# A change to a kernel

A Trainium2 kernel in Tile for eight cores. Each change is traced through the code before it is run; then its result is given, and at the end why.

## The inputs

From the reference program:

~~~python
kernel_name = 'mk_xattn_ffn_d1_seqx_r2_9a55a3'
~~~

The reference program's inputs, by name, type and shape, before any split over the cores:

~~~text
x: bfloat16 [2, 2048, 512]
ctx_1024: bfloat16 [2, 77, 512]
L0_xattn_Wq: bfloat16 [512, 512]
L0_xattn_bq: bfloat16 [512]
L0_xattn_Wk: bfloat16 [512, 512]
L0_xattn_bk: bfloat16 [512]
L0_xattn_Wv: bfloat16 [512, 512]
L0_xattn_bv: bfloat16 [512]
L0_xattn_Wo: bfloat16 [512, 512]
L0_xattn_bo: bfloat16 [512]
L0_ffn_Wg: bfloat16 [512, 2048]
L0_ffn_bg: bfloat16 [2048]
L0_ffn_Wu: bfloat16 [512, 2048]
L0_ffn_bu: bfloat16 [2048]
L0_ffn_Wd: bfloat16 [2048, 512]
L0_ffn_bd: bfloat16 [512]
L0_ffn_Wq: bfloat16 [512, 512]
L0_ffn_keys: bfloat16 [4, 64, 2, 64]
L0_ffn_down_embed: bfloat16 [2048, 512]
L0_ffn_up_embed: bfloat16 [2048, 512]
~~~

## The kernel

This version passes the check below.

~~~python
from contextlib import ExitStack
import concourse.bass as bass
from concourse import mybir
BF = mybir.dt.bfloat16
F32 = mybir.dt.float32
I32 = mybir.dt.int32
U32 = mybir.dt.uint32
ALU = mybir.AluOpType
ACTF = mybir.ActivationFunctionType
AX = mybir.AxisListType
H = 16
E = 32
S = 77
D = 512
NT = 4
SCALE = E ** -0.5
def input_shard_spec():
    return {
        "x": ("core_a", ("core_b", "hbm"), None),
        "ctx_1024": ("core_a", None, None),
    }
def kernel(tc, ins, outs):
    nc = tc.nc
    out = outs[0]
    pe, dve, act, pool, sp = nc.tensor, nc.vector, nc.scalar, nc.gpsimd, nc.sync
    with ExitStack() as st:
        cst = st.enter_context(tc.tile_pool(name="cst", bufs=1))
        wk = st.enter_context(tc.tile_pool(name="wk", bufs=2))
        est = ExitStack()
        ear = est.enter_context(tc.tile_pool(name="ear", bufs=1))
        ps2 = st.enter_context(tc.tile_pool(name="ps2", bufs=2, space=bass.MemoryType.PSUM))
        ps1 = st.enter_context(tc.tile_pool(name="ps1", bufs=4, space=bass.MemoryType.PSUM))
        def w2():
            return ps2.tile([128, 2, 512], F32, name="w2", tag="w2")
        def w1(dt=F32):
            return ps1.tile([128, 512 if dt == F32 else 1024], dt, name="w1", tag="w1")
        act.preload_act_table_set("natural_log_exp_and_others")
        x_sb = ear.tile([128, NT, D], BF, name="x_sb")
        for T in range(NT):
            sp.dma_start(out=x_sb[:, T, :], in_=ins["x"][0, T * 128:T * 128 + 128, :])
        def load_w(eng, key, kc, n, name, pool_=cst, tag=None, bufs=1, parts=1):
            t = pool_.tile([128, kc, n], BF, name=name, tag=tag or name, bufs=bufs)
            src = ins[key][:, :].rearrange("(c p) n -> p c n", p=128)
            if parts > 1 and kc == 4:
                m = n // parts
                for i in range(parts):
                    eng.dma_start(out=t[:, :, i * m:i * m + m], in_=src[:, :, i * m:i * m + m])
            elif parts > 1:
                m = kc // parts
                for i in range(parts):
                    eng.dma_start(out=t[:, i * m:i * m + m, :], in_=src[:, i * m:i * m + m, :])
            else:
                eng.dma_start(out=t[:], in_=src)
            return t
        ctx_sb = ear.tile([S, D], BF, name="ctx_sb")
        act.dma_start(out=ctx_sb[:], in_=ins["ctx_1024"][0, :, :])
        bias_n = ear.tile([40, 128], BF, name="bias_n")
        for i, (key, n) in enumerate([("L0_xattn_bq", 4), ("L0_xattn_bk", 4), ("L0_ffn_bg", 16), ("L0_ffn_bu", 16)]):
            o = [0, 4, 8, 24][i]
            act.dma_start(out=bias_n[o:o + n, :], in_=ins[key][:].rearrange("(c p) -> c p", p=128))
        ident = cst.tile([128, 128], BF, name="ident")
        dve.memset(ident[:], 1.0)
        pool.affine_select(out=ident[:], in_=ident[:], pattern=[[-1, 128]], compare_op=ALU.is_equal,
                           fill=0.0, base=0, channel_multiplier=1)
        kbd = ear.tile([128, 4, 4, S], BF, name="kbd")
        dve.memset(kbd[:], 0.0)
        vaug = ear.tile([S, H, E + 1], BF, name="vaug")
        dve.memset(vaug[:, :, E:E + 1], 1.0)
        gbd = ear.tile([128, 4, 128], BF, name="gbd")
        dve.memset(gbd[:], 0.0)
        eps = cst.tile([128, 1], F32, name="eps")
        dve.memset(eps[:], 1e-5)
        sel = ear.tile([16, H, S], BF, name="sel")
        pool.tensor_copy(sel[:], ident[0:16, 0:16].unsqueeze(2).to_broadcast([16, H, S]))
        wk_n = load_w(sp, "L0_xattn_Wk", 4, D, "wk_n", ear, "nat", 4)
        wq_n = load_w(sp, "L0_xattn_Wq", 4, D, "wq_n", ear, "nat", 4)
        wv_n = load_w(sp, "L0_xattn_Wv", 4, D, "wv_n", ear, "nat", 4)
        wo_n = load_w(sp, "L0_xattn_Wo", 4, D, "wo_n", ear, "nat", 4)
        bo_b = ear.tile([128, D], BF, name="bo_b")
        pool.dma_start(out=bo_b[:], in_=ins["L0_xattn_bo"][:].partition_broadcast(128))
        bv_b = ear.tile([S, D], BF, name="bv_b")
        pool.dma_start(out=bv_b[:], in_=ins["L0_xattn_bv"][:].partition_broadcast(S))
        keys_n = ear.tile([64, 2, 4, 64], BF, name="keys_n")
        for p in range(2):
            pool.dma_start(out=keys_n[:, p], in_=ins["L0_ffn_keys"][:, :, p, :].rearrange("h k n -> k h n"))
        bd_b = ear.tile([128, D], BF, name="bd_b")
        pool.dma_start(out=bd_b[:], in_=ins["L0_ffn_bd"][:].partition_broadcast(128))
        wf_n = load_w(sp, "L0_ffn_Wq", 4, D, "wf_n", ear, "nat", 4)
        wg = load_w(sp, "L0_ffn_Wg", 4, 2048, "wg", parts=2)
        wu = load_w(sp, "L0_ffn_Wu", 4, 2048, "wu", parts=2)
        dn_n = load_w(sp, "L0_ffn_down_embed", 16, D, "dn_n", cst, "hs", parts=2)
        wd = load_w(sp, "L0_ffn_Wd", 16, D, "wd")
        up = load_w(sp, "L0_ffn_up_embed", 16, D, "up")
        iota_f = wk.tile([128, 128], F32, name="iota_f", bufs=1)
        pool.iota(iota_f[:], pattern=[[1, 128]], base=0, channel_multiplier=0, allow_small_or_imprecise_dtypes=True)
        iota_b = cst.tile([128, 128], BF, name="iota_b")
        pool.tensor_copy(iota_b[:], iota_f[:])
        def ln(src, dst):
            stt = wk.tile([128, 6], F32, name="bn6")
            dve.bn_stats(stt[:], src)
            mv = wk.tile([128, 2], F32, name="bn2")
            dve.bn_aggr(mv[:], stt[:])
            lnv = wk.tile([128, 1], F32, name="lnv")
            act.activation(lnv[:], mv[:, 1:2], ACTF.Ln, bias=eps[:], scale=1.0)
            rstd = wk.tile([128, 1], F32, name="rstd")
            act.activation(rstd[:], lnv[:], ACTF.Exp, scale=-0.5)
            dve.tensor_scalar(dst, src, mv[:, 0:1], rstd[:], op0=ALU.subtract, op1=ALU.mult)
        xn = ear.tile([128, NT, D], BF, name="xn", tag="xa")
        xnT = ear.tile([128, 4, 512], BF, name="xnT")
        def transpose_tile(src, dst, copy):
            pt = w1(BF)
            for dc in range(4):
                pe.transpose(pt[:, dc * 128:dc * 128 + 128], src[:, dc * 128:dc * 128 + 128], ident[:])
            copy(dst, pt[:, 0:512].rearrange("p (c t) -> p c t", c=4))
        def transpose_w(src, name, copy2):
            dst = ear.tile([128, 4, 512], BF, name=name, tag="natT", bufs=4)
            for dc in range(4):
                pt = w1(BF)
                for oc in range(4):
                    pe.transpose(pt[:, oc * 128:oc * 128 + 128], src[:, oc, dc * 128:dc * 128 + 128], ident[:])
                copy2[dc % 2](dst[:, dc, :], pt[:, 0:512])
            return dst
        vc, ac_ = dve.tensor_copy, act.copy
        for T in range(NT):
            ln(x_sb[:, T, :], xn[:, T, :])
        bias_p = w1(BF)
        pe.transpose(bias_p[:, 0:40], bias_n[:], ident[0:40, 0:40])
        bias = cst.tile([128, 40], F32, name="bias")
        ac_(bias[:], bias_p[:, 0:40])
        ctxT = ear.tile([128, 4, S], BF, name="ctxT")
        pt = w1(BF)
        for dc in range(4):
            pe.transpose(pt[:, dc * 128:dc * 128 + S], ctx_sb[:, dc * 128:dc * 128 + 128], ident[0:S, 0:S])
        ac_(ctxT[:], pt[:, 0:512].rearrange("p (c t) -> p c t", c=4)[:, :, 0:S])
        for T in range(NT):
            transpose_tile(xn[:, T, :], xnT[:, :, T * 128:T * 128 + 128], ac_)
        wkT = transpose_w(wk_n, "wkT", (ac_, ac_))
        for oc in range(4):
            pk = w1()
            for dc in range(4):
                pe.matmul(pk[:, 0:S], wkT[:, dc, oc * 128:oc * 128 + 128], ctxT[:, dc, :], start=dc == 0, stop=dc == 3)
            for g in range(4):
                o, i, b = (kbd[32 * g:32 * g + 32, oc, g, :], pk[32 * g:32 * g + 32, 0:S],
                           bias[32 * g:32 * g + 32, 4 + oc:5 + oc])
                if g % 2:
                    dve.tensor_scalar(o, i, b, None, op0=ALU.add)
                else:
                    act.activation(o, i, ACTF.Identity, bias=b, scale=1.0)
        wqT = transpose_w(wq_n, "wqT", (ac_, vc))
        qT = ear.tile([128, 4, 512], BF, name="qT")
        for oc in range(4):
            pq = w1()
            for dc in range(4):
                pe.matmul(pq[:], wqT[:, dc, oc * 128:oc * 128 + 128], xnT[:, dc, :], start=dc == 0, stop=dc == 3)
            if oc % 2:
                act.activation(qT[:, oc, :], pq[:], ACTF.Identity, bias=bias[:, oc:oc + 1], scale=1.0)
            else:
                dve.tensor_scalar(qT[:, oc, :], pq[:], bias[:, oc:oc + 1], None, op0=ALU.add)
        x1 = cst.tile([128, NT, D], F32, name="x1")
        for T in range(NT):
            pool.tensor_tensor(x1[:, T, :], x_sb[:, T, :], bo_b[:], op=ALU.add)
        hT = cst.tile([128, 4, 512], BF, name="hT")
        hb = ear.tile([128, NT, D], BF, name="hb")
        at = ear.tile([128, NT, D], BF, name="at", tag="xa")
        nm = ear.tile([128, NT, H], BF, name="nm")
        wvT = woT = None
        for hf in range(2):
            c0 = hf * 256
            pn = w1(BF)
            for T in (2 * hf, 2 * hf + 1):
                for half in range(2):
                    pm = w2()
                    for j in range(2):
                        oc = 2 * half + j
                        pe.matmul(pm[:, j, 0:4 * S], qT[:, oc, T * 128:T * 128 + 128],
                                  kbd[:, oc, :, :], start=True, stop=True)
                    dve.tensor_reduce(nm[:, T, 8 * half:8 * half + 8].rearrange("p (a b) -> p a b", a=2),
                                      pm[:, :, 0:4 * S].rearrange("p j (g s) -> p j g s", g=4),
                                      axis=AX.X, op=ALU.max, negate=True)
                pe.transpose(pn[0:16, (T % 2) * 128:(T % 2) * 128 + 128], nm[:, T, :], ident[:])
            nmT = ear.tile([16, 256], BF, name="nmT", bufs=2)
            dve.tensor_copy(nmT[:], pn[0:16, 0:256])
            if hf == 0:
                wvT = transpose_w(wv_n, "wvT", (ac_, vc))
                pv = w1()
                for dc in range(4):
                    pe.matmul(pv[0:S, :], ctxT[:, dc, :], wvT[:, dc, :], start=dc == 0, stop=dc == 3)
                dve.tensor_tensor(vaug[:, :, 0:E], pv[0:S, :].rearrange("p (h e) -> p h e", h=H),
                                  bv_b[:].rearrange("p (h e) -> p h e", h=H), op=ALU.add)
            PT = ear.tile([S, H, 256], BF, name="PT", bufs=2)
            for oc in range(4):
                pp = w2()
                ppv = pp[0:S].rearrange("p j (a t) -> p (j a) t", a=2)
                for g in range(4):
                    h = 4 * oc + g
                    pe.matmul(ppv[:, g, :], kbd[:, oc, g, :], qT[:, oc, c0:c0 + 256], start=True, stop=False)
                    pe.matmul(ppv[:, g, :], sel[:, h, :], nmT[:], start=False, stop=True)
                act.activation(PT[:, 4 * oc:4 * oc + 4, :], ppv, ACTF.Exp, scale=SCALE)
            if hf == 0:
                woT = transpose_w(wo_n, "woT", (ac_, vc))
            for T in (2 * hf, 2 * hf + 1):
                po = w2()
                for h in range(H):
                    pe.matmul(po[:, h // 8, (h % 8) * 33:(h % 8) * 33 + 33], PT[:, h, (T % 2) * 128:(T % 2) * 128 + 128],
                              vaug[:, h, :], start=True, stop=True)
                pov = po[:, :, 0:264].rearrange("p j (h e) -> p j h e", h=8)
                rs = wk.tile([128, 2, 8, 1], F32, name="rs")
                dve.reciprocal(rs[:], pov[:, :, :, 32:33])
                for j in range(2):
                    dve.tensor_tensor(at[:, T, j * 256:j * 256 + 256].rearrange("p (h e) -> p h e", h=8),
                                      pov[:, j, :, 0:32], rs[:, j].to_broadcast([128, 8, 32]), op=ALU.mult)
                atT = ear.tile([128, 4, 128], BF, name="atT", bufs=2)
                transpose_tile(at[:, T, :], atT[:], ac_)
                px = w1()
                for oc in range(4):
                    pe.matmul(px[:], atT[:, oc, :], woT[:, oc, :], start=oc == 0, stop=oc == 3)
                dve.tensor_tensor(x1[:, T, :], px[:], x1[:, T, :], op=ALU.add)
                ln(x1[:, T, :], hb[:, T, :])
                transpose_tile(hb[:, T, :], hT[:, :, T * 128:T * 128 + 128], ac_)
                pool.tensor_tensor(x1[:, T, :], x1[:, T, :], bd_b[:], op=ALU.add)
        wfT = transpose_w(wf_n, "wfT", (ac_, ac_))
        pkk = w1(BF)
        for p in range(2):
            for hp in range(2):
                c = p * 2 + hp
                pe.transpose(pkk[:, c * 64:c * 64 + 64], keys_n[:, p, 2 * hp:2 * hp + 2, :].rearrange("k h n -> k (h n)"),
                             ident[0:64, 0:64])
        for j in range(2):
            ac_(gbd[64 * j:64 * j + 64, :, 64 * j:64 * j + 64],
                pkk[64 * j:64 * j + 64, 0:256].rearrange("p (c k) -> p c k", c=4))
        G = cst.tile([128, 4, 512], BF, name="G")
        for dc in range(4):
            pg = w1()
            for c in range(4):
                pe.matmul(pg[:, c * 128:c * 128 + 128], wfT[:, c, dc * 128:dc * 128 + 128], gbd[:, c, :],
                          start=True, stop=True)
            ac_(G[:, dc, :], pg[:])
        est.close()
        lat = st.enter_context(tc.tile_pool(name="lat", bufs=1, reuse_waits="tile"))
        Rt = []
        for i in range(2):
            r = lat.tile([128, 32, 4, 16], BF, name=f"R{i}")
            pool.memset(r[:], 0.0)
            Rt.append(r)
        CT = lat.tile([128, 16, 512], BF, name="CT")
        def topk(T, v8, i8, s8, k8):
            t = T % 2
            psim = w1()
            for dc in range(4):
                pe.matmul(psim[:], hT[:, dc, T * 128:T * 128 + 128], G[:, dc, :], start=dc == 0, stop=dc == 3)
            sim = wk.tile([128, 512], F32, name="sim")
            ac_(sim[:], psim[:])
            for j in range(8):
                dve.max(v8[:, t, j, :], sim[:, j * 64:j * 64 + 64])
                dve.max_index(i8[:, t, j, :], v8[:, t, j, :], sim[:, j * 64:j * 64 + 64])
            alls = wk.tile([128, 4, 8, 8], F32, name="alls")
            dve.tensor_tensor(alls[:], v8[:, t, 0:4, :].unsqueeze(3).to_broadcast([128, 4, 8, 8]),
                              v8[:, t, 4:8, :].unsqueeze(2).to_broadcast([128, 4, 8, 8]), op=ALU.add)
            for h in range(4):
                a64 = alls[:, h].rearrange("p a b -> p (a b)")
                dve.max(s8[:, t, h, :], a64)
                dve.max_index(k8[:, t, h, :], s8[:, t, h, :], a64)
        def picks(v8, i8, s8, k8):
            NH = 8
            N = NH * 8
            tmp = lambda shape, dt, name: lat.tile(shape, dt, name=name, bufs=1)
            s8f = s8[:].rearrange("p t h k -> p (t h) k")
            e8 = tmp([128, NH, 8], F32, "e8")
            dve.tensor_tensor(e8[:], s8f, s8f[:, :, 0:1].to_broadcast([128, NH, 8]), op=ALU.subtract)
            act.activation(e8[:], e8[:], ACTF.Exp)
            z8 = tmp([128, NH, 1], F32, "z8")
            dve.tensor_reduce(z8[:, :, 0], e8[:], axis=AX.X, op=ALU.add)
            dve.reciprocal(z8[:], z8[:])
            w8 = tmp([128, N], F32, "w8")
            dve.tensor_tensor(w8[:].rearrange("p (n k) -> p n k", k=8), e8[:], z8[:].to_broadcast([128, NH, 8]),
                              op=ALU.mult)
            i8f = tmp([128, 2, 8, 8], BF, "i8f")
            dve.tensor_copy(i8f[:], i8[:])
            gat = []
            for half in range(2):
                ai = tmp([128, N], U32, f"ai{half}")
                k8f = k8[:].rearrange("p t h k -> p (t h k)")
                if half == 0:
                    dve.tensor_scalar(ai[:], k8f, 3, None, op0=ALU.logical_shift_right)
                else:
                    dve.tensor_scalar(ai[:], k8f, 7, None, op0=ALU.bitwise_and)
                af = tmp([128, N], BF, f"af{half}")
                dve.tensor_copy(af[:], ai[:])
                oh = tmp([128, N, 8], BF, f"oh{half}")
                dve.tensor_tensor(oh[:], af[:].unsqueeze(2).to_broadcast([128, N, 8]),
                                  iota_b[:, 0:8].unsqueeze(1).to_broadcast([128, N, 8]), op=ALU.is_equal)
                for t in range(2):
                    o = oh[:, t * 32:t * 32 + 32, :].rearrange("p (h k) a -> p h k a", h=4)
                    dve.tensor_tensor(o, o, i8f[:, t, 4 * half:4 * half + 4, :].unsqueeze(2).to_broadcast([128, 4, 8, 8]),
                                      op=ALU.mult)
                g = tmp([128, N], F32, f"g{half}")
                dve.tensor_reduce(g[:], oh[:], axis=AX.X, op=ALU.add)
                gat.append(g)
            idx = tmp([128, N], F32, "idx")
            dve.scalar_tensor_tensor(idx[:], gat[0][:], 64.0, gat[1][:], op0=ALU.mult, op1=ALU.add)
            idi = tmp([128, N], I32, "idi")
            dve.tensor_scalar(idi[:], idx[:], 2047.0, None, op0=ALU.min)
            idT = tmp([128, N], I32, "idT")
            dve.transpose(idT[:], idi[:])
            wT = tmp([128, N], F32, "wT")
            dve.transpose(wT[:], w8[:])
            vi = tmp([128, N], I32, "vi")
            dve.tensor_scalar(vi[:], idT[:], 127, None, op0=ALU.bitwise_and)
            ci = tmp([128, N], I32, "ci")
            dve.tensor_scalar(ci[:], idT[:], 7, None, op0=ALU.logical_shift_right)
            v2 = lat.tile([128, N, 2], BF, name="v2", bufs=2)
            dve.tensor_copy(v2[:], vi[:].unsqueeze(2).to_broadcast([128, N, 2]))
            c2 = lat.tile([128, N, 2], BF, name="c2", bufs=2)
            dve.tensor_copy(c2[:], ci[:].unsqueeze(2).to_broadcast([128, N, 2]))
            wb = lat.tile([128, N], BF, name="wb", bufs=2)
            dve.tensor_copy(wb[:], wT[:])
            return v2, c2, wb
        def onehots(T, v2, c2, wb):
            t = T % 2
            L = lat.tile([128, 32, 64, 2], BF, name="L", bufs=2)
            dve.tensor_tensor(L[:], iota_b[:].rearrange("p (v o) -> p v o", o=2).unsqueeze(1).to_broadcast([128, 32, 64, 2]),
                              v2[:, t * 32:t * 32 + 32, :].unsqueeze(2).to_broadcast([128, 32, 64, 2]), op=ALU.is_equal)
            oc = wk.tile([128, 32, 8, 2], BF, name="oc")
            dve.tensor_tensor(oc[:], iota_b[:, 0:16].rearrange("p (v o) -> p v o", o=2).unsqueeze(1).to_broadcast([128, 32, 8, 2]),
                              c2[:, t * 32:t * 32 + 32, :].unsqueeze(2).to_broadcast([128, 32, 8, 2]), op=ALU.is_equal)
            R = Rt[T % 2]
            for q in range(4):
                p0 = 32 * q
                pool.tensor_tensor(R[p0:p0 + 32, :, q, :], oc[p0:p0 + 32].rearrange("p g a o -> p g (a o)"),
                                   wb[p0:p0 + 32, t * 32:t * 32 + 32].unsqueeze(2).to_broadcast([32, 32, 16]), op=ALU.mult)
            return L, R
        def combine(T, L, R):
            for half in range(2):
                pc = w2()
                pcv = pc[:].rearrange("p a (g u) -> p (a g) u", u=64)
                for gg in range(16):
                    g = half * 16 + gg
                    pe.matmul(pcv[:, gg, :], L[:, g].rearrange("p v o -> p (v o)"), R[:, g].rearrange("p q c -> p (q c)"),
                              start=True, stop=True)
                pr = pcv.rearrange("p g (q c) -> p q c g", q=4)
                for q in range(4):
                    t0 = T * 128 + q * 32 + half * 16
                    act.copy(CT[:, :, t0:t0 + 16], pr[:, q])
        def route(hf):
            v8 = lat.tile([128, 2, 8, 8], F32, name="v8", bufs=2)
            i8 = lat.tile([128, 2, 8, 8], U32, name="i8", bufs=2)
            s8 = lat.tile([128, 2, 4, 8], F32, name="s8", bufs=2)
            k8 = lat.tile([128, 2, 4, 8], U32, name="k8", bufs=2)
            for T in (2 * hf, 2 * hf + 1):
                topk(T, v8, i8, s8, k8)
            return picks(v8, i8, s8, k8)
        pk0 = route(0)
        pk1 = route(1)
        hm = lat.tile([128, 16, 512], BF, name="hm")
        dnT = cst.tile([128, 4, 2048], BF, name="dnT")
        def mlp(f):
            pp = w2()
            for j, w in enumerate((wg, wu)):
                for dc in range(4):
                    pe.matmul(pp[:, j, :], w[:, dc, f * 128:f * 128 + 128], hT[:, dc, :], start=dc == 0, stop=dc == 3)
            sg = wk.tile([128, 512], BF, name="sg")
            act.activation(sg[:], pp[:, 0, :], ACTF.Silu, bias=bias[:, 8 + f:9 + f], scale=1.0)
            dve.scalar_tensor_tensor(hm[:, f, :], pp[:, 1, :], bias[:, 24 + f:25 + f], sg[:], op0=ALU.add, op1=ALU.mult)
        def down_t(c):
            pt = w1(BF)
            for dc in range(4):
                pe.transpose(pt[:, dc * 128:dc * 128 + 128], dn_n[:, c, dc * 128:dc * 128 + 128], ident[:])
            ac_(dnT[:, :, c * 128:c * 128 + 128], pt[:, 0:512].rearrange("p (c t) -> p c t", c=4))
        for f in range(16):
            mlp(f)
            down_t(f)
            if f == 4:
                lr = [onehots(0, *pk0), onehots(1, *pk0)]
            if f == 8:
                combine(0, *lr[0])
            if f == 10:
                combine(1, *lr[1])
                lr += [onehots(2, *pk1), onehots(3, *pk1)]
        combine(2, *lr[2])
        combine(3, *lr[3])
        hs = cst.tile([128, 16, 512], BF, name="hs", tag="hs")
        for c in range(0, 16, 2):
            pp = w2()
            for j in range(2):
                for dc in range(4):
                    pe.matmul(pp[:, j, :], dnT[:, dc, (c + j) * 128:(c + j) * 128 + 128], hT[:, dc, :],
                              start=dc == 0, stop=dc == 3)
            act.activation(hs[:, c:c + 2, :], pp[:], ACTF.Silu)
            dve.tensor_tensor(hs[:, c:c + 2, :], hs[:, c:c + 2, :], CT[:, c:c + 2, :], op=ALU.mult)
        y = lat.tile([128, NT, D], BF, name="y")
        ev = [cst.tile([128, 2, 8, D], BF, name="evA", tag="wg"), cst.tile([128, 2, 8, D], BF, name="evB", tag="wu")]
        ov = out[:, :, :].flatten_outer_dims().rearrange("(r t p) d -> p r t d", r=8, p=128)
        with tc.collective(replica_groups=[list(range(8))], shared_outs=[ev[0][:], ev[1][:]], sems=NT) as cc:
            for T in range(NT):
                py = w1()
                n = 0
                for a, w in ((hm, wd), (hs, up)):
                    for f in range(16):
                        pe.matmul(py[:], a[:, f, T * 128:T * 128 + 128], w[:, f, :], start=n == 0, stop=n == 31)
                        n += 1
                dve.tensor_tensor(y[:, T, :], py[:], x1[:, T, :], op=ALU.add)
                dst = ev[T // 2][:, T % 2]
                cc.remote_dma_broadcast_einops(dst, y[:, T, :], remote_sem=cc.sems[T], repeat="R p f -> S p R f")
            for T in range(NT):
                dst = ev[T // 2][:, T % 2]
                cc.wait_inc(cc.sems[T], 16, acquire=[dst])
                for r0 in (0, 4):
                    (sp if r0 else act).dma_start(out=ov[:, r0:r0 + 4, T], in_=dst[:, r0:r0 + 4])
~~~

## The check

Each version is built for the chip and then run in the instruction-level simulator with its race detector on. The run must end, and the outputs must be finite and agree with the reference within bounds. A version can fail by a data race, a semaphore race, a deadlock, NaN or inf, wrong values, a read of memory that it has not written, or a refusal by the build. The simulator fills memory that was never written with NaN and refuses most reads of bytes that still belong to an earlier tile. Tile gives a tile its slot at its first write; tiles of one tag take their slots in the order in which the code first writes them, while other ready work may be reordered; a deadlock over slots is found when the kernel is built.

## Change 1, to the kernel above

~~~diff
--- before.py
+++ after.py
@@ -34,63 +34,65 @@
             return ps2.tile([128, 2, 512], F32, name="w2", tag="w2")
         def w1(dt=F32):
             return ps1.tile([128, 512 if dt == F32 else 1024], dt, name="w1", tag="w1")
-        act.preload_act_table_set("natural_log_exp_and_others")
+        act.preload_act_table_set("exp_and_others")
         x_sb = ear.tile([128, NT, D], BF, name="x_sb")
         for T in range(NT):
-            sp.dma_start(out=x_sb[:, T, :], in_=ins["x"][0, T * 128:T * 128 + 128, :])
-        def load_w(eng, key, kc, n, name, pool_=cst, tag=None, bufs=1, parts=1):
-            t = pool_.tile([128, kc, n], BF, name=name, tag=tag or name, bufs=bufs)
-            src = ins[key][:, :].rearrange("(c p) n -> p c n", p=128)
-            if parts > 1 and kc == 4:
-                m = n // parts
-                for i in range(parts):
-                    eng.dma_start(out=t[:, :, i * m:i * m + m], in_=src[:, :, i * m:i * m + m])
-            elif parts > 1:
-                m = kc // parts
-                for i in range(parts):
-                    eng.dma_start(out=t[:, i * m:i * m + m, :], in_=src[:, i * m:i * m + m, :])
-            else:
-                eng.dma_start(out=t[:], in_=src)
-            return t
+            (sp, act)[T % 2].dma_start(out=x_sb[:, T, :], in_=ins["x"][0, T * 128:T * 128 + 128, :])
         ctx_sb = ear.tile([S, D], BF, name="ctx_sb")
         act.dma_start(out=ctx_sb[:], in_=ins["ctx_1024"][0, :, :])
-        bias_n = ear.tile([40, 128], BF, name="bias_n")
-        for i, (key, n) in enumerate([("L0_xattn_bq", 4), ("L0_xattn_bk", 4), ("L0_ffn_bg", 16), ("L0_ffn_bu", 16)]):
-            o = [0, 4, 8, 24][i]
-            act.dma_start(out=bias_n[o:o + n, :], in_=ins[key][:].rearrange("(c p) -> c p", p=128))
+        def load_w(eng, key, kc, n, name, pool_=cst, parts=1):
+            t = pool_.tile([128, kc, n], BF, name=name)
+            src = ins[key][:, :].rearrange("(c p) n -> p c n", p=128)
+            m = n // parts
+            for i in range(parts):
+                eng.dma_start(out=t[:, :, i * m:i * m + m], in_=src[:, :, i * m:i * m + m])
+            return t
+        def load_t(key, n, name, pool_=ear):
+            t = pool_.tile([128, 4, n], BF, name=name)
+            sp.dma_start(out=t[:], in_=ins[key][:, :], transpose=True)
+            return t
+        wkT = load_t("L0_xattn_Wk", D, "wkT")
+        wqT = load_t("L0_xattn_Wq", D, "wqT")
+        wvT = load_t("L0_xattn_Wv", D, "wvT")
+        wfT = load_t("L0_ffn_Wq", D, "wfT")
+        woT = load_t("L0_xattn_Wo", D, "woT")
+        wg = load_w(sp, "L0_ffn_Wg", 4, 2048, "wg", parts=2)
+        wu = load_w(sp, "L0_ffn_Wu", 4, 2048, "wu", parts=2)
+        dnT = load_t("L0_ffn_down_embed", 2048, "dnT", cst)
+        wd = load_w(sp, "L0_ffn_Wd", 16, D, "wd")
+        up = load_w(sp, "L0_ffn_up_embed", 16, D, "up")
         ident = cst.tile([128, 128], BF, name="ident")
         dve.memset(ident[:], 1.0)
         pool.affine_select(out=ident[:], in_=ident[:], pattern=[[-1, 128]], compare_op=ALU.is_equal,
                            fill=0.0, base=0, channel_multiplier=1)
         kbd = ear.tile([128, 4, 4, S], BF, name="kbd")
         dve.memset(kbd[:], 0.0)
-        vaug = ear.tile([S, H, E + 1], BF, name="vaug")
-        dve.memset(vaug[:, :, E:E + 1], 1.0)
-        gbd = ear.tile([128, 4, 128], BF, name="gbd")
-        dve.memset(gbd[:], 0.0)
-        eps = cst.tile([128, 1], F32, name="eps")
-        dve.memset(eps[:], 1e-5)
-        sel = ear.tile([16, H, S], BF, name="sel")
-        pool.tensor_copy(sel[:], ident[0:16, 0:16].unsqueeze(2).to_broadcast([16, H, S]))
-        wk_n = load_w(sp, "L0_xattn_Wk", 4, D, "wk_n", ear, "nat", 4)
-        wq_n = load_w(sp, "L0_xattn_Wq", 4, D, "wq_n", ear, "nat", 4)
-        wv_n = load_w(sp, "L0_xattn_Wv", 4, D, "wv_n", ear, "nat", 4)
-        wo_n = load_w(sp, "L0_xattn_Wo", 4, D, "wo_n", ear, "nat", 4)
+        ones = ear.tile([128, 128], BF, name="ones")
+        dve.memset(ones[:], 1.0)
+        bk_r = ear.tile([1, D], BF, name="bk_r")
+        pool.dma_start(out=bk_r[:], in_=ins["L0_xattn_bk"][:].unsqueeze(0))
+        bias_n = ear.tile([36, 128], BF, name="bias_n")
+        for key, o, n in (("L0_xattn_bq", 0, 4), ("L0_ffn_bg", 4, 16), ("L0_ffn_bu", 20, 16)):
+            pool.dma_start(out=bias_n[o:o + n, :], in_=ins[key][:].rearrange("(c p) -> c p", p=128))
         bo_b = ear.tile([128, D], BF, name="bo_b")
         pool.dma_start(out=bo_b[:], in_=ins["L0_xattn_bo"][:].partition_broadcast(128))
         bv_b = ear.tile([S, D], BF, name="bv_b")
         pool.dma_start(out=bv_b[:], in_=ins["L0_xattn_bv"][:].partition_broadcast(S))
+        nm = ear.tile([128, NT, 4, 32], BF, name="nm")
+        pool.memset(nm[:], 0.0)
+        sel = ear.tile([128, 4, S], BF, name="sel")
+        pool.memset(sel[:], 1.0)
+        for g in range(4):
+            p0 = 32 * g
+            pool.affine_select(out=sel[p0:p0 + 32], in_=sel[p0:p0 + 32], pattern=[[-1, 4], [0, S]],
+                               compare_op=ALU.is_equal, fill=0.0, base=0, channel_multiplier=1)
         keys_n = ear.tile([64, 2, 4, 64], BF, name="keys_n")
         for p in range(2):
             pool.dma_start(out=keys_n[:, p], in_=ins["L0_ffn_keys"][:, :, p, :].rearrange("h k n -> k h n"))
+        gbd = ear.tile([128, 4, 128], BF, name="gbd")
+        pool.memset(gbd[:], 0.0)
         bd_b = ear.tile([128, D], BF, name="bd_b")
         pool.dma_start(out=bd_b[:], in_=ins["L0_ffn_bd"][:].partition_broadcast(128))
-        wf_n = load_w(sp, "L0_ffn_Wq", 4, D, "wf_n", ear, "nat", 4)
-        wg = load_w(sp, "L0_ffn_Wg", 4, 2048, "wg", parts=2)
-        wu = load_w(sp, "L0_ffn_Wu", 4, 2048, "wu", parts=2)
-        dn_n = load_w(sp, "L0_ffn_down_embed", 16, D, "dn_n", cst, "hs", parts=2)
-        wd = load_w(sp, "L0_ffn_Wd", 16, D, "wd")
-        up = load_w(sp, "L0_ffn_up_embed", 16, D, "up")
         iota_f = wk.tile([128, 128], F32, name="iota_f", bufs=1)
         pool.iota(iota_f[:], pattern=[[1, 128]], base=0, channel_multiplier=0, allow_small_or_imprecise_dtypes=True)
         iota_b = cst.tile([128, 128], BF, name="iota_b")
@@ -100,33 +102,19 @@
             dve.bn_stats(stt[:], src)
             mv = wk.tile([128, 2], F32, name="bn2")
             dve.bn_aggr(mv[:], stt[:])
-            lnv = wk.tile([128, 1], F32, name="lnv")
-            act.activation(lnv[:], mv[:, 1:2], ACTF.Ln, bias=eps[:], scale=1.0)
             rstd = wk.tile([128, 1], F32, name="rstd")
-            act.activation(rstd[:], lnv[:], ACTF.Exp, scale=-0.5)
+            pool.tensor_scalar(rstd[:], mv[:, 1:2], 1e-5, -0.5, op0=ALU.add, op1=ALU.pow)
             dve.tensor_scalar(dst, src, mv[:, 0:1], rstd[:], op0=ALU.subtract, op1=ALU.mult)
-        xn = ear.tile([128, NT, D], BF, name="xn", tag="xa")
+        xn = ear.tile([128, NT, D], BF, name="xn")
         xnT = ear.tile([128, 4, 512], BF, name="xnT")
         def transpose_tile(src, dst, copy):
             pt = w1(BF)
             for dc in range(4):
                 pe.transpose(pt[:, dc * 128:dc * 128 + 128], src[:, dc * 128:dc * 128 + 128], ident[:])
             copy(dst, pt[:, 0:512].rearrange("p (c t) -> p c t", c=4))
-        def transpose_w(src, name, copy2):
-            dst = ear.tile([128, 4, 512], BF, name=name, tag="natT", bufs=4)
-            for dc in range(4):
-                pt = w1(BF)
-                for oc in range(4):
-                    pe.transpose(pt[:, oc * 128:oc * 128 + 128], src[:, oc, dc * 128:dc * 128 + 128], ident[:])
-                copy2[dc % 2](dst[:, dc, :], pt[:, 0:512])
-            return dst
         vc, ac_ = dve.tensor_copy, act.copy
         for T in range(NT):
             ln(x_sb[:, T, :], xn[:, T, :])
-        bias_p = w1(BF)
-        pe.transpose(bias_p[:, 0:40], bias_n[:], ident[0:40, 0:40])
-        bias = cst.tile([128, 40], F32, name="bias")
-        ac_(bias[:], bias_p[:, 0:40])
         ctxT = ear.tile([128, 4, S], BF, name="ctxT")
         pt = w1(BF)
         for dc in range(4):
@@ -134,19 +122,18 @@
         ac_(ctxT[:], pt[:, 0:512].rearrange("p (c t) -> p c t", c=4)[:, :, 0:S])
         for T in range(NT):
             transpose_tile(xn[:, T, :], xnT[:, :, T * 128:T * 128 + 128], ac_)
-        wkT = transpose_w(wk_n, "wkT", (ac_, ac_))
+        bias_p = w1(BF)
+        pe.transpose(bias_p[:, 0:36], bias_n[:], ident[0:36, 0:36])
+        bias = cst.tile([128, 36], F32, name="bias")
+        ac_(bias[:], bias_p[:, 0:36])
+        pk = w1()
+        pkv = pk[:, 0:4 * S].rearrange("p (c s) -> p c s", c=4)
         for oc in range(4):
-            pk = w1()
-            for dc in range(4):
-                pe.matmul(pk[:, 0:S], wkT[:, dc, oc * 128:oc * 128 + 128], ctxT[:, dc, :], start=dc == 0, stop=dc == 3)
-            for g in range(4):
-                o, i, b = (kbd[32 * g:32 * g + 32, oc, g, :], pk[32 * g:32 * g + 32, 0:S],
-                           bias[32 * g:32 * g + 32, 4 + oc:5 + oc])
-                if g % 2:
-                    dve.tensor_scalar(o, i, b, None, op0=ALU.add)
-                else:
-                    act.activation(o, i, ACTF.Identity, bias=b, scale=1.0)
-        wqT = transpose_w(wq_n, "wqT", (ac_, vc))
+            for dc in range(4):
+                pe.matmul(pkv[:, oc, :], wkT[:, dc, oc * 128:oc * 128 + 128], ctxT[:, dc, :], start=dc == 0, stop=False)
+            pe.matmul(pkv[:, oc, :], bk_r[:, oc * 128:oc * 128 + 128], ones[0:1, 0:S], start=False, stop=True)
+        for g in range(4):
+            (ac_, vc)[g % 2](kbd[32 * g:32 * g + 32, :, g, :], pkv[32 * g:32 * g + 32])
         qT = ear.tile([128, 4, 512], BF, name="qT")
         for oc in range(4):
             pq = w1()
@@ -159,66 +146,73 @@
         x1 = cst.tile([128, NT, D], F32, name="x1")
         for T in range(NT):
             pool.tensor_tensor(x1[:, T, :], x_sb[:, T, :], bo_b[:], op=ALU.add)
+        vv = ear.tile([S, D], BF, name="vv")
         hT = cst.tile([128, 4, 512], BF, name="hT")
         hb = ear.tile([128, NT, D], BF, name="hb")
-        at = ear.tile([128, NT, D], BF, name="at", tag="xa")
-        nm = ear.tile([128, NT, H], BF, name="nm")
-        wvT = woT = None
-        for hf in range(2):
-            c0 = hf * 256
+        G = cst.tile([128, 4, 512], BF, name="G")
+        def values():
+            pv = w1()
+            for dc in range(4):
+                pe.matmul(pv[0:S, :], ctxT[:, dc, :], wvT[:, dc, :], start=dc == 0, stop=dc == 3)
+            dve.tensor_tensor(vv[:], pv[0:S, :], bv_b[:], op=ALU.add)
+        def row_max(hf):
             pn = w1(BF)
             for T in (2 * hf, 2 * hf + 1):
-                for half in range(2):
-                    pm = w2()
-                    for j in range(2):
-                        oc = 2 * half + j
-                        pe.matmul(pm[:, j, 0:4 * S], qT[:, oc, T * 128:T * 128 + 128],
-                                  kbd[:, oc, :, :], start=True, stop=True)
-                    dve.tensor_reduce(nm[:, T, 8 * half:8 * half + 8].rearrange("p (a b) -> p a b", a=2),
-                                      pm[:, :, 0:4 * S].rearrange("p j (g s) -> p j g s", g=4),
+                for oc in range(4):
+                    pm = w1()
+                    pe.matmul(pm[:, 0:4 * S], qT[:, oc, T * 128:T * 128 + 128], kbd[:, oc, :, :], start=True, stop=True)
+                    dve.tensor_reduce(nm[:, T, :, oc], pm[:, 0:4 * S].rearrange("p (g s) -> p g s", g=4),
                                       axis=AX.X, op=ALU.max, negate=True)
-                pe.transpose(pn[0:16, (T % 2) * 128:(T % 2) * 128 + 128], nm[:, T, :], ident[:])
-            nmT = ear.tile([16, 256], BF, name="nmT", bufs=2)
-            dve.tensor_copy(nmT[:], pn[0:16, 0:256])
-            if hf == 0:
-                wvT = transpose_w(wv_n, "wvT", (ac_, vc))
-                pv = w1()
-                for dc in range(4):
-                    pe.matmul(pv[0:S, :], ctxT[:, dc, :], wvT[:, dc, :], start=dc == 0, stop=dc == 3)
-                dve.tensor_tensor(vaug[:, :, 0:E], pv[0:S, :].rearrange("p (h e) -> p h e", h=H),
-                                  bv_b[:].rearrange("p (h e) -> p h e", h=H), op=ALU.add)
+                pe.transpose(pn[:, (T % 2) * 128:(T % 2) * 128 + 128], nm[:, T].rearrange("p g o -> p (g o)"), ident[:])
+            nmT = ear.tile([128, 256], BF, name="nmT", bufs=2)
+            dve.tensor_copy(nmT[:], pn[:, 0:256])
+            return nmT
+        def probs(hf, nmT):
+            c0 = hf * 256
             PT = ear.tile([S, H, 256], BF, name="PT", bufs=2)
             for oc in range(4):
-                pp = w2()
-                ppv = pp[0:S].rearrange("p j (a t) -> p (j a) t", a=2)
+                pp = [w2(), w2()]
                 for g in range(4):
-                    h = 4 * oc + g
-                    pe.matmul(ppv[:, g, :], kbd[:, oc, g, :], qT[:, oc, c0:c0 + 256], start=True, stop=False)
-                    pe.matmul(ppv[:, g, :], sel[:, h, :], nmT[:], start=False, stop=True)
-                act.activation(PT[:, 4 * oc:4 * oc + 4, :], ppv, ACTF.Exp, scale=SCALE)
-            if hf == 0:
-                woT = transpose_w(wo_n, "woT", (ac_, vc))
+                    p0 = 32 * g
+                    pe.matmul(pp[g // 2][0:S, g % 2, 0:256], kbd[p0:p0 + 32, oc, g, :], qT[p0:p0 + 32, oc, c0:c0 + 256],
+                              start=True, stop=False, tile_position=(p0, 0))
+                for g in range(4):
+                    p0 = 32 * g
+                    pe.matmul(pp[g // 2][0:S, g % 2, 0:256], sel[p0:p0 + 32, oc, :], nmT[p0:p0 + 32, :],
+                              start=False, stop=True, tile_position=(p0, 0))
+                for j in range(2):
+                    h = 4 * oc + 2 * j
+                    act.activation(PT[:, h:h + 2, :], pp[j][0:S, :, 0:256], ACTF.Exp, scale=SCALE)
+            return PT
+        def attend(hf, PT):
+            atT = ear.tile([128, 4, 256], BF, name="atT", bufs=2)
+            for o2 in range(2):
+                po = w2()
+                for oc in (2 * o2, 2 * o2 + 1):
+                    c = (oc % 2) * 256
+                    for k in range(2):
+                        for g in range(4):
+                            h = 4 * oc + g
+                            pe.matmul(po[32 * g:32 * g + 32, k, c:c + 256], ones[0:S, 0:32] if k else vv[:, h * 32:h * 32 + 32],
+                                      PT[:, h, :], start=True, stop=True, tile_position=(0, 32 * g))
+                rs = wk.tile([128, 512], F32, name="rs")
+                dve.reciprocal(rs[:], po[:, 1, :])
+                dve.tensor_tensor(atT[:, 2 * o2:2 * o2 + 2, :].rearrange("p c t -> p (c t)"), po[:, 0, :], rs[:], op=ALU.mult)
             for T in (2 * hf, 2 * hf + 1):
-                po = w2()
-                for h in range(H):
-                    pe.matmul(po[:, h // 8, (h % 8) * 33:(h % 8) * 33 + 33], PT[:, h, (T % 2) * 128:(T % 2) * 128 + 128],
-                              vaug[:, h, :], start=True, stop=True)
-                pov = po[:, :, 0:264].rearrange("p j (h e) -> p j h e", h=8)
-                rs = wk.tile([128, 2, 8, 1], F32, name="rs")
-                dve.reciprocal(rs[:], pov[:, :, :, 32:33])
-                for j in range(2):
-                    dve.tensor_tensor(at[:, T, j * 256:j * 256 + 256].rearrange("p (h e) -> p h e", h=8),
-                                      pov[:, j, :, 0:32], rs[:, j].to_broadcast([128, 8, 32]), op=ALU.mult)
-                atT = ear.tile([128, 4, 128], BF, name="atT", bufs=2)
-                transpose_tile(at[:, T, :], atT[:], ac_)
                 px = w1()
                 for oc in range(4):
-                    pe.matmul(px[:], atT[:, oc, :], woT[:, oc, :], start=oc == 0, stop=oc == 3)
+                    pe.matmul(px[:], atT[:, oc, (T % 2) * 128:(T % 2) * 128 + 128], woT[:, oc, :], start=oc == 0, stop=oc == 3)
                 dve.tensor_tensor(x1[:, T, :], px[:], x1[:, T, :], op=ALU.add)
                 ln(x1[:, T, :], hb[:, T, :])
                 transpose_tile(hb[:, T, :], hT[:, :, T * 128:T * 128 + 128], ac_)
                 pool.tensor_tensor(x1[:, T, :], x1[:, T, :], bd_b[:], op=ALU.add)
-        wfT = transpose_w(wf_n, "wfT", (ac_, ac_))
+        nmA = row_max(0)
+        values()
+        pA = probs(0, nmA)
+        nmB = row_max(1)
+        attend(0, pA)
+        pB = probs(1, nmB)
+        attend(1, pB)
         pkk = w1(BF)
         for p in range(2):
             for hp in range(2):
@@ -228,7 +222,6 @@
         for j in range(2):
             ac_(gbd[64 * j:64 * j + 64, :, 64 * j:64 * j + 64],
                 pkk[64 * j:64 * j + 64, 0:256].rearrange("p (c k) -> p c k", c=4))
-        G = cst.tile([128, 4, 512], BF, name="G")
         for dc in range(4):
             pg = w1()
             for c in range(4):
@@ -243,13 +236,15 @@
             pool.memset(r[:], 0.0)
             Rt.append(r)
         CT = lat.tile([128, 16, 512], BF, name="CT")
-        def topk(T, v8, i8, s8, k8):
+        def simil(T):
+            psim = w1()
+            for dc in range(4):
+                pe.matmul(psim[:], hT[:, dc, T * 128:T * 128 + 128], G[:, dc, :], start=dc == 0, stop=dc == 3)
+            sim = lat.tile([128, 512], F32, name="sim", bufs=NT)
+            ac_(sim[:], psim[:])
+            return sim
+        def topk(T, sim, v8, i8, s8, k8):
             t = T % 2
-            psim = w1()
-            for dc in range(4):
-                pe.matmul(psim[:], hT[:, dc, T * 128:T * 128 + 128], G[:, dc, :], start=dc == 0, stop=dc == 3)
-            sim = wk.tile([128, 512], F32, name="sim")
-            ac_(sim[:], psim[:])
             for j in range(8):
                 dve.max(v8[:, t, j, :], sim[:, j * 64:j * 64 + 64])
                 dve.max_index(i8[:, t, j, :], v8[:, t, j, :], sim[:, j * 64:j * 64 + 64])
@@ -347,48 +342,38 @@
             s8 = lat.tile([128, 2, 4, 8], F32, name="s8", bufs=2)
             k8 = lat.tile([128, 2, 4, 8], U32, name="k8", bufs=2)
             for T in (2 * hf, 2 * hf + 1):
-                topk(T, v8, i8, s8, k8)
+                topk(T, sims[T], v8, i8, s8, k8)
             return picks(v8, i8, s8, k8)
-        pk0 = route(0)
-        pk1 = route(1)
+        sims = [simil(T) for T in range(NT)]
         hm = lat.tile([128, 16, 512], BF, name="hm")
-        dnT = cst.tile([128, 4, 2048], BF, name="dnT")
         def mlp(f):
             pp = w2()
             for j, w in enumerate((wg, wu)):
                 for dc in range(4):
                     pe.matmul(pp[:, j, :], w[:, dc, f * 128:f * 128 + 128], hT[:, dc, :], start=dc == 0, stop=dc == 3)
             sg = wk.tile([128, 512], BF, name="sg")
-            act.activation(sg[:], pp[:, 0, :], ACTF.Silu, bias=bias[:, 8 + f:9 + f], scale=1.0)
-            dve.scalar_tensor_tensor(hm[:, f, :], pp[:, 1, :], bias[:, 24 + f:25 + f], sg[:], op0=ALU.add, op1=ALU.mult)
-        def down_t(c):
-            pt = w1(BF)
-            for dc in range(4):
-                pe.transpose(pt[:, dc * 128:dc * 128 + 128], dn_n[:, c, dc * 128:dc * 128 + 128], ident[:])
-            ac_(dnT[:, :, c * 128:c * 128 + 128], pt[:, 0:512].rearrange("p (c t) -> p c t", c=4))
-        for f in range(16):
-            mlp(f)
-            down_t(f)
-            if f == 4:
-                lr = [onehots(0, *pk0), onehots(1, *pk0)]
-            if f == 8:
-                combine(0, *lr[0])
-            if f == 10:
-                combine(1, *lr[1])
-                lr += [onehots(2, *pk1), onehots(3, *pk1)]
-        combine(2, *lr[2])
-        combine(3, *lr[3])
-        hs = cst.tile([128, 16, 512], BF, name="hs", tag="hs")
-        for c in range(0, 16, 2):
+            act.activation(sg[:], pp[:, 0, :], ACTF.Silu, bias=bias[:, 4 + f:5 + f], scale=1.0)
+            dve.scalar_tensor_tensor(hm[:, f, :], pp[:, 1, :], bias[:, 20 + f:21 + f], sg[:], op0=ALU.add, op1=ALU.mult)
+        hs = cst.tile([128, 16, 512], BF, name="hs")
+        def expert(c):
             pp = w2()
             for j in range(2):
                 for dc in range(4):
                     pe.matmul(pp[:, j, :], dnT[:, dc, (c + j) * 128:(c + j) * 128 + 128], hT[:, dc, :],
                               start=dc == 0, stop=dc == 3)
             act.activation(hs[:, c:c + 2, :], pp[:], ACTF.Silu)
+        for f in range(16):
+            mlp(f)
+        for c in range(0, 16, 2):
+            expert(c)
+        for hf in range(2):
+            pk_ = route(hf)
+            for T in (2 * hf, 2 * hf + 1):
+                combine(T, *onehots(T, *pk_))
+        for c in range(0, 16, 2):
             dve.tensor_tensor(hs[:, c:c + 2, :], hs[:, c:c + 2, :], CT[:, c:c + 2, :], op=ALU.mult)
         y = lat.tile([128, NT, D], BF, name="y")
-        ev = [cst.tile([128, 2, 8, D], BF, name="evA", tag="wg"), cst.tile([128, 2, 8, D], BF, name="evB", tag="wu")]
+        ev = [cst.tile([128, 2, 8, D], BF, name="evA", tag="dnT"), cst.tile([128, 2, 8, D], BF, name="evB", tag="wg")]
         ov = out[:, :, :].flatten_outer_dims().rearrange("(r t p) d -> p r t d", r=8, p=128)
         with tc.collective(replica_groups=[list(range(8))], shared_outs=[ev[0][:], ev[1][:]], sems=NT) as cc:
             for T in range(NT):
~~~

### Trace

1. The diff in order.
- The preload set becomes `exp_and_others`. The `x_sb` loads alternate SP and ACT.
- Natural weight loads plus PE transposes give way to `load_t` (DMA transposes on SP) for `wkT, wqT, wvT, wfT, woT` in `ear` and `dnT` in `cst`.
- `load_w` loses its `tag`. `vaug` and `eps` go; `ones`, `bk_r`, a padded `nm` and a new `sel` come.
- `bias` shrinks from 40 to 36 columns. `ln` uses one Pool `pow`.
- K is built in one bank, `pk`, with a bias matmul.
- Attention splits into `values`, `row_max`, `probs` (row tiles) and `attend` (column tiles).
- `sim` moves to `lat` with four buffers. MLP and expert work precede routing.
- `hs` gets its own space; `ev` takes tags `dnT` and `wg`.

2. Tags. Does the missing `tag` in `load_w`/`load_t` make every weight share one slot named `t`? The unchanged `tmp` lambda also passes only `name=name`, and `e8`, `z8`, `w8` are live together at `bufs=1`; `R0` and `R1` likewise. So the name gives the tag. `evA` with `tag="dnT"` therefore meets dnT: 4·2048·2 = 16384 bytes against 2·8·512·2 = 16384. `evB` over `wg` is equal too.

3. Transposing loads. Needed: `wkT[p, dc, o] = Wk[o, dc*128+p]`, since the matmul reads `wkT[:, dc, oc*128:...]`. Transposing `[512,512]` gives 512 rows, folded to `[128,4,512]` with the chunk in the middle. `dnT` folds `[2048,512]` the same way. The Trainium skill's DMA page requires HWDGE issue, an SBUF destination, 2-byte data and partitions a multiple of 16. SP, BF, and 512 or 2048 rows satisfy that; the inputs are already loaded uncast into BF tiles by SP. All six are on SP, so there is only one transposing stream. How the builder folds a 3-D output of a 2-D transpose is not printed; this remains a risk.

4. `ln`. Is `pool.tensor_scalar(rstd, mv[:,1:2], 1e-5, -0.5, add, pow)` legal? Both operands are SBUF fp32, so Pool's ban on PSUM is not touched. It computes (var+eps)^-0.5, equal to the old Ln/Exp pair. The Trainium skill does not say whether Pool supports `pow`; a small risk.

5. Biases. `bias_n` rows: bq 0–3, bg 4–19, bu 20–35, total 36, matching `ident[0:36,0:36]`. Readers are `bias[:, oc]`, `4+f` (last 19) and `20+f` (last 35). All fit. K's bias no longer comes from here.

6. K in one bank. For oc=0: four matmuls with start at dc=0, then `bk_r[:, 0:128]` against `ones[0:1, 0:S]`, K=1, adding bk per output row. Group oc=1 then starts and clears the bank's written-bits. Does that spoil group 0? Group 0 is finished by then, and its data stays. Could oc=1's start overtake group 0's bias matmul, which needs `bk_r`? Same-bank TensorE pairs are kept in queue order by Tile's bank tracker, so no. 4·77 = 308 fp32 columns fit 512. The copies to `kbd[32g:32g+32, :, g, :]` follow the DVE memset and keep the diagonal blocks.

7. `row_max`. `nm[:, T, :, oc]` receives four values at stride 32, so transposed partition 32g+oc holds head 4oc+g; the rest is Pool zeros, hence no unwritten read. Slots: pm0–3, then `pn` at its first transpose, then pm4–7, and `pn` again. Does pm7 need `pn`'s slot in the four-slot tag? Slots come from a free pool, so pm4–7 cycle through the other three, each freed by its reduce. A strict ring would block, but that is not how allocation is described. No cycle.

8. `sel`. Value is partition − oc with `base=0`, taken within the slice `sel[p0:p0+32]`. If the channel counts from the slice, sel[32g+oc, oc, :] = 1 and the product gives −max. If it were absolute, groups 1–3 would subtract nothing; softmax would be unchanged short of overflow. Neither reading harms finite modest scores.

9. `probs`. Row tiles p0 = 0, 32, 64, 96 write `pp[g//2][0:S, g%2, 0:256]`. The PSUM page warns that different row tiles must not write one bank together. g=0 and 1 take the two banks of the first tile, g=2 and 3 those of the second: four row tiles, four banks. The `sel` matmul for g repeats its own row tile and bank with start=False. For oc=1 a slot is reused only after its `Exp` read, which itself waits for both matmuls. K=32 on both operands starts at p0, matching `tile_position`. `PT[:, 4oc+2j : +2]` receives heads in order. Collision closed.

10. `attend`. Column tiles write `po[32g:32g+32, k, c:c+256]`; all use rows 0–76, the same row tile, so quadrants only. Each matmul starts and stops alone, so the clearing at c=256 loses nothing. After 16 matmuls both banks are wholly written: 4 quadrants × 2 halves. `po[:,1,:]` holds sums of PT over its S partitions, broadcast over 32 partitions; `rs` is [128,512]; the multiply has one PSUM input. Flattening (c t) matches atT[:, 2·o2 + oc%2, :]. Partition 32g+e of chunk oc is feature oc·128+32g+e, as `woT` expects. The final T reads columns 128–255.

11. Order of calls. `nmB` precedes `attend(0)`; `nmT` and `PT` have two buffers each. `values()` writes `vv` before `attend`. Within `probs`, `w2` holds at most the two `pp` tiles, each released by ACT. PSUM: 2·2+4 = 8 banks.

12. Space with `lat` open. cst: six weight-sized tiles 98304, x1 8192, hT and G 8192, small 672: 115360. wk: 10944. lat: R 8192, CT 16384, sim 8192, routing 3072+5664+1280, L 16384, hm 16384, y 4096: 79648. The sum is 205952, under about 212,800 by about 6.7 KiB. `ear`, about 75 KiB, is smaller than `lat`.

13. Back half. `sims` is assigned before `route` is called, and four buffers hold T=0..3. Every expert `Silu` writes `hs` before the multiply by `CT`, whose 16 chunks are filled by the combine of T=0..3. `R` alternates by T%2, with the old combine tracked by Tile. `dnT` is last read by `expert`, `wg` by `mlp`, both before the final matmuls; the ev tiles follow as shared outputs. The per-T semaphores and waits are unchanged.

14. Activation set. Silu lies outside the preloaded set; the ScalarE page says the back end inserts a load before each activation needing one. Only time changes.

15. Weighing. No fault was followed to a failure. The remaining risks are builder acceptance of the folded transpose and of Pool `pow`, then top-k sensitivity to rounding. The riskiest new access is the row-tiled write, closed by `pp[g // 2][0:S, g % 2, 0:256]`, one bank per row tile. The forecast is a pass.

Verdict before the run: it passes the check (chance of passing: 77 in 100).

### Result

The version was refused by the build.

~~~text
AssertionError: tensor_scalar on nc.gpsimd: op0=add and op1=pow must each be one of bypass, add, subtract, mult, max, min, is_equal, is_gt, is_ge, is_le, is_lt, the Pool engine's TENSOR_SCALAR op set (neuron-cc: NCC_IXCG966 "Instruction engine check failed (Pool)"; a bit-vector op pair is a Vector-engine-only form there, NCC_IBIR766). not_equal and the bit-vector ops run on nc.vector.tensor_scalar; divide, pow, mod and abs_max on neither engine's tensor_scalar
~~~

## Trying a fix

The message refuses a `tensor_scalar` on `nc.gpsimd` whose second operation is `pow`: it is outside the Pool set, and the last clause puts `pow` on neither engine's `tensor_scalar`. The line is in `ln`, `pool.tensor_scalar(rstd[:], mv[:, 1:2], 1e-5, -0.5, op0=ALU.add, op1=ALU.pow)`, which the change put in place of the `Ln` and `Exp` activations. Moving it to `dve` would not help. Step 4 only weighed this as a small risk. A repair has to supply (var + 1e-5)^-0.5 from accepted instructions, as exp(-0.5 · ln(var + eps)) does. The old form uses the `eps` tile as bias and `lnv` between the two activations. `natural_log_exp_and_others` holds both functions, so the preload line returns with them. No other printed line uses `pow`; all calls of `ln` share this body.

~~~diff
--- before.py
+++ after.py
@@ -35,5 +35,5 @@
         def w1(dt=F32):
             return ps1.tile([128, 512 if dt == F32 else 1024], dt, name="w1", tag="w1")
-        act.preload_act_table_set("exp_and_others")
+        act.preload_act_table_set("natural_log_exp_and_others")
         x_sb = ear.tile([128, NT, D], BF, name="x_sb")
         for T in range(NT):
@@ -68,4 +68,6 @@
         kbd = ear.tile([128, 4, 4, S], BF, name="kbd")
         dve.memset(kbd[:], 0.0)
+        eps = cst.tile([128, 1], F32, name="eps")
+        dve.memset(eps[:], 1e-5)
         ones = ear.tile([128, 128], BF, name="ones")
         dve.memset(ones[:], 1.0)
@@ -104,5 +106,7 @@
             dve.bn_aggr(mv[:], stt[:])
             rstd = wk.tile([128, 1], F32, name="rstd")
-            pool.tensor_scalar(rstd[:], mv[:, 1:2], 1e-5, -0.5, op0=ALU.add, op1=ALU.pow)
+            lnv = wk.tile([128, 1], F32, name="lnv")
+            act.activation(lnv[:], mv[:, 1:2], ACTF.Ln, bias=eps[:], scale=1.0)
+            act.activation(rstd[:], lnv[:], ACTF.Exp, scale=-0.5)
             dve.tensor_scalar(dst, src, mv[:, 0:1], rstd[:], op0=ALU.subtract, op1=ALU.mult)
         xn = ear.tile([128, NT, D], BF, name="xn")
~~~

The refused operation is gone, and the two activations are those of the passing kernel. The new tiles `eps` and `lnv` hold 4 bytes a partition each, in one and two buffers; even padded they fit the space left by step 12. The transposing loads stand before the first `ln` call, so tracing got past them. Their folded order, the row and column tiles and the back half remain untested and carry most of the risk. Chance of passing: 72 in 100.

The patched version passed the check.

The run confirms that the `Ln` and `Exp` pair cures the fault and that the folded transposes, row tiles and column tiles pass the check; the patched version was not run on a chip. It gives up the change's Pool `pow` and its preload set. The restored preload line was not tested alone, so its need is not proven. A `Sqrt` activation followed by `dve.reciprocal` would be another form in the same place.

## Why change 1 failed

The deciding rule comes from the message: both operations of a Pool `tensor_scalar` must belong to that instruction's own set, whatever the operands are. Here they were fp32 in SBUF and not at fault. Before the change `ln` took the power through two ScalarE activations, so no such operation was asked of either engine's `tensor_scalar`. The refusal came as soon as `ln(x_sb[:, T, :], xn[:, T, :])` was traced for T = 0.

On a chip. The build refuses this version, so no program exists and nothing reaches a chip.

The trace in hindsight. Step 4 went wrong. It checked memory, dtype and arithmetic, left open whether the engine accepts the operation in that instruction, and still priced this as "a small risk". The printed code showed that the form had no precedent: the passing kernel contains no `ALU.pow` and calls no `pool.tensor_scalar` at all. The op list itself is printed nowhere before the message. Step 15 listed Pool `pow` as a remaining risk but did not rank it first.

Step 12's total holds. Its `lat` sum of 79648 counts `z8`, 8·4 = 32 bytes, within the 5664, and its figures for `wk` and the small `cst` tiles round each tile up to a multiple of 32 bytes; the patched version fits with two small tiles more, `eps` and `lnv`.

The folded transposes that step 3 doubted remain in the patched version.

To carry over. When a change moves arithmetic to another engine's instruction, check each ALU op against that engine's set for that very instruction; an op with no use in the passing kernel, such as `pow` in a Pool `tensor_scalar`, is an open refusal risk rather than a small one.
